# A change to a kernel

A Trainium2 kernel in raw Bass. Each change is traced through the code before it is run; then its result is given, and at the end why.

## The inputs

From the reference program:

~~~python
kernel_name = 'mk_flamingo_gated_d4_seqx_r8_d970b9'
~~~

The reference program's inputs, by name, type and shape:

~~~text
x: float32 [4, 256, 256]
ctx_512: float32 [4, 256, 64]
g_xattn: float32 [4]
g_ffn: float32 [4]
L0_xattn_Wq: float32 [64, 64]
L0_xattn_Wk: float32 [64, 64]
L0_xattn_gamma_raw: float32 []
L0_ffn_gate_w: float32 [16, 256]
L0_ffn_w13: float32 [16, 352, 256]
L0_ffn_w2: float32 [16, 256, 176]
L0_ffn_sw13: float32 [704, 256]
L0_ffn_sw2: float32 [256, 352]
L1_xattn_Wq: float32 [2048, 256]
L1_xattn_w_kc_q: float32 [16, 128, 192]
L1_xattn_w_kc_kv: float32 [16, 128, 64]
L1_xattn_W_qr: float32 [16, 192, 64]
L1_xattn_W_kr: float32 [16, 64, 64]
L1_xattn_Wo: float32 [256, 2048]
L1_ffn_w1: float32 [704, 256]
L1_ffn_w2: float32 [704, 256]
L1_ffn_w3: float32 [256, 704]
L2_xattn_Wc: float32 [256, 256]
L2_xattn_bc: float32 [256]
L2_ffn_W_base: float32 [256, 256]
L2_ffn_b_base: float32 [256]
L2_ffn_W_router: float32 [8, 256]
L2_ffn_A_w: float32 [8, 8, 256]
L2_ffn_B_w: float32 [8, 256, 8]
L3_xattn_Wq: float32 [256, 256]
L3_xattn_Wkv_expand: float32 [512, 64]
L3_xattn_Wout: float32 [256, 256]
L3_ffn_Wr: float32 [256, 8]
L3_ffn_br: float32 [8]
L3_ffn_Wd: float32 [8, 256, 16]
L3_ffn_bd: float32 [8, 16]
L3_ffn_Wu: float32 [8, 16, 256]
L3_ffn_bu: float32 [8, 256]
~~~

## The kernel

This version passes the check below. Parts that the changes do not touch are left out, as marked.

~~~python
from contextlib import ExitStack
import concourse.bass as bass
from concourse import mybir
F32 = mybir.dt.float32
BF16 = mybir.dt.bfloat16
ACT = mybir.ActivationFunctionType
ALU = mybir.AluOpType
AX = mybir.AxisListType.X
P = 128
NB = 4
S = 256
D = 256
TILES = NB * S // P
NH = 16
DC = 64
TOPK = int(S * 0.3)
E0, I0, K0 = 16, 176, 6
# ... lines 18 to 23 stand in the diff
E2, R2 = 8, 8
E3, R3 = 8, 16
LOW = -3.0e38
BONUS = 3.0 * (1.0 - 1.0 / 625.0)
# ... lines 28 to 37 stand in the diff
}
def front(phase, b):
    if phase == "latent":
# ... lines 41 to 46 left out
def attention_fills(phase):
# ... lines 48 to 50 left out
    order = sum(front(phase, 0), [])
# ... lines 52 to 61 left out
    for b in range(NB):
# ... lines 63 to 83 left out
        if ahead:
            order.append((7, "max", b + 1, 0))
            if not stacked:
                order.append((7, "turn", b + 1, 0))
        if stacked:
# ... lines 89 to 97 stand in the diff
                banks[bank].append((phase, what, b, k))
        else:
            for bank, n in FILLS[phase].items():
                banks[bank] += [(phase, b, k) for b in range(NB) for k in range(n)]
    return banks
BANK_FILLS = all_fills()
def fills_before(phase, bank):
    for n, key in enumerate(BANK_FILLS[bank]):
        if key[0] in PHASES[PHASES.index(phase):]:
            return n
    return len(BANK_FILLS[bank])
def fill(phase, bank, b, k):
    return fills_before(phase, bank) + b * FILLS[phase][bank] + k + 1
def fill_at(phase, what, b, k=0):
    for bank, keys in BANK_FILLS.items():
        if (phase, what, b, k) in keys:
            return bank, keys.index((phase, what, b, k)) + 1
    raise KeyError((phase, what, b, k))
def build(nc, a, out):
    with ExitStack() as ctx:
        def sb(name, shape, dt=F32):
            return ctx.enter_context(nc.sbuf_tensor(name, shape, dt))
        def sem(name):
            return ctx.enter_context(nc.semaphore(name))
        PS = ctx.enter_context(nc.psum_tensor("PS", [P, 8, 512], F32))
        X = sb("X", [P, TILES, D])
# ... lines 124 to 131 left out
        ident = sb("ident", [P, P])
        identb = sb("identb", [P, P], BF16)
        ones = sb("ones", [P, P])
# ... lines 135 to 138 left out
        W_g = sb("W_g", [P, 2, F0])
        W_u = sb("W_u", [P, 2, F0])
        W_d = sb("W_d", [P, CH0, D])
        W_r = sb("W_r", [P, 2, E0])
        sel_e = sb("sel_e", [3 * PART, F0], BF16)
# ... lines 144 to 147 left out
        CT = [sb(f"CT{p}", [3 * PART, S], BF16) for p in range(2)]
# ... lines 149 to 158 left out
        NW = sb("NW", [P, 2, NH * DC])
        PM = sb("PM", [P, NH // 2, D])
# ... lines 161 to 164 left out
        def areas(flat, start):
            at = [start]
            def cut(parts, *shape):
                n = 1
                for x in shape:
                    n *= x
                v = flat[0:parts, at[0]:at[0] + n]
                at[0] += n
                assert at[0] <= flat.shape[1]
                if len(shape) == 2:
                    return v.rearrange("p (a b) -> p a b", a=shape[0])
                if len(shape) == 3:
                    return v.rearrange("p (a b c) -> p a b c", a=shape[0], b=shape[1])
                return v
            return cut
        arena = sb("arena", [P, 8992])
        FG = NH // 4
        fold_w = []
# ... lines 183 to 186 left out
        W_d_flat = W_d[:, :, :].rearrange("p a b -> p (a b)")
        cut = areas(arena, 0)
# ... lines 189 to 194 left out
        cut = areas(arena, 0)
        VB = [cut(P, 2, 512) for _ in range(2)]
        cut = areas(arena, 4096 + 2048)
        OTN, OTR = cut(P, 4, S), cut(P, 4, S)
# ... lines 199 to 213 stand in the diff
                n *= x
            v = cut(parts, n // 2).bitcast(BF16)
# ... lines 216 to 218 left out
        cut = areas(W_d_flat, 0)
# ... lines 220 to 222 left out
        cut = areas(mlp_w, 0)
        KS = [half(cut, ALL_ROWS, NH, S) for _ in range(2)]
        NM3, RM = sb("NM3", [NH, 3, S], BF16), sb("RM", [NH, S])
        cut = areas(W_g[:, :, :].rearrange("p a b -> p (a b)"), 0)
# ... lines 227 to 233 left out
        cut = areas(W_u[:, :, :].rearrange("p a b -> p (a b)"), 0)
# ... lines 235 to 243 left out
        sel_den = sb("sel_den", [P, P])
        maskS = sb("maskS", [P, P], BF16)
# ... lines 246 to 252 stand in the diff
        HW = sb("HW", [P, 2, P])
        HWT = sb("HWT", [P, S])
# ... lines 255 to 259 left out
        filled = [sem(f"bank_filled{k}") for k in range(8)]
        drained = [sem(f"bank_drained{k}") for k in range(8)]
        consts_set = sem("consts_set")
        ident_ready = sem("ident_ready")
# ... lines 264 to 270 stand in the diff
        stored = sem("stored")
        v_step = sem("v_step")
# ... lines 273 to 291 stand in the diff
        exp_ready = sem("exp_ready")
        block = ctx.enter_context(nc.Block())
        def pairs(eng, body):
            with eng.Fori(0, NB // 2) as j:
                for p in range(2):
                    body(j * 2 + p, p, (j * 2 + 1) if p == 0 else (j * -2 + 2))
# ... lines 298 to 301 left out
        def _(sp):
            xv = a["x"].rearrange("(t p) d -> p t d", p=P)
            sp.dma_start(ctxT[0:DC, :], a["ctxT"]).then_inc(first_loaded, 16)
            sp.dma_start(wqk0[:, :, :], a["wqk0"]).then_inc(first_loaded, 16)
            sp.dma_start(ident[:, :], a["ident"]).then_inc(first_loaded, 16)
            sp.dma_start(gates[:, :], a["gates"]).then_inc(first_loaded, 16)
            sp.dma_start(X[:, :, :], xv).then_inc(first_loaded, 16)
            def fold_group(n):
# ... lines 310 to 338 stand in the diff
                              (wb_2, "wb_2"), (ra_2, "ra_2"), (bt_2, "bt_2"),
                              (biasb_2, "biasb_2"), (wq_3, "wq_3"), (wk_3, "wk_3"), (wv_3, "wv_3"),
# ... lines 341 to 343 left out
                sp.dma_start(dst, a[name]).then_inc(late_loaded, 16)
            def place_max(phase):
                for b in range(NB):
                    if phase == "latent":
                        bank, value = fill_at(phase, "max", b)
                        sp.wait_ge(drained[bank], value)
                        sp.dma_start(qT1[b % 2][DC:DC + 1, :, :], NMT).then_inc(max_placed, 16)
                        continue
                    sp.wait_ge(max_split, b + 1 + (NB if phase == "causal" else 0))
                    for part in range(3):
                        row = ROWS + part
                        sp.dma_start(QS[b % 2][row:row + 1, :, :], NM3[:, part, :]).then_inc(max_placed, 16)
            place_max("latent")
            sp.wait_ge(filled[6], fill("ternary", 6, NB - 1, 0))
            for p in range(2):
                sp.dma_start(KS[p][ROWS:ALL_ROWS, :, :], a["key_ones"]).then_inc(ones_set, 16)
# ... lines 360 to 362 left out
            for b in range(NB):
                sp.wait_ge(drained[6], fill("adapter", 6, b, 0))
                sp.dma_start(ov[:, 2 * b:2 * b + 2, :], X[:, 2 * b:2 * b + 2, :]).then_inc(stored, 16)
            sp.wait_ge(stored, 16 * NB)
        LATE = 16 * 18
        @block.gpsimd
        def _(pool):
            def rstd(n, first=False):
                pool.wait_ge(mv_ready, n + 1)
                if not first:
                    pool.wait_ge(xn_ready, n)
                pool.tensor_tensor(RS[:, :], MV[:, :, 1], eps[:, :], ALU.add).then_inc(g_step, 1)
# ... lines 375 to 390 stand in the diff
            def rotate(b):
                p = b % 2
                if b >= 2:
                    bank, value = fill_at("latent", "y", b - 2)
# ... lines 395 to 401 left out
                pool.tensor_tensor(v2, ctxNs[:, 2 * b:2 * b + 2, :], rn[1], ALU.mult).then_inc(kv_ready, 1)
                pool.wait_ge(kv_ready, n + 1)
                pool.tensor_tensor(r3[:, :], ctxT[0:DC, s], ropeT[:, 0, :], ALU.mult)
                pool.tensor_tensor(r4[:, :], ctxTs[:, s], ropeT[:, 1, :], ALU.mult).then_inc(kv_ready, 1)
                pool.wait_ge(kv_ready, n + 2)
                pool.tensor_tensor(VV[p][:, :, DC:2 * DC], v1, v2, ALU.add).then_inc(kv_ready, 1)
                pool.wait_ge(kv_ready, n + 3)
                pool.tensor_tensor(KR[p][0:DC, :], r3[:, :], r4[:, :], ALU.add).then_inc(kv_ready, 1)
# ... lines 410 to 418 left out
            pool.wait_ge(thr_ready, 1)
            for k, (w, c) in enumerate(((w12[:, 0:2, :], 0), (w12[:, 2:4, :], 1), (w3[:, 0:5, :], 2),
# ... lines 421 to 424 left out
                pool.tensor_scalar(less[0:parts, 0:n], wf, thr[0:parts, 1, c:c + 1], None, ALU.is_lt) \
                    .then_inc(ternary_ready, 1)
                pool.tensor_scalar(wf, wf, thr[0:parts, 0, c:c + 1], None, ALU.is_gt) \
                    .then_inc(ternary_ready, 1)
                pool.wait_ge(ternary_ready, 3 * k + 2)
                pool.tensor_tensor(wf, wf, less[0:parts, 0:n], ALU.subtract).then_inc(ternary_ready, 1)
                pool.wait_ge(ternary_ready, 3 * k + 3)
# ... lines 432 to 440 left out
        def _(act):
            act.wait_ge(first_loaded, 16 * N_FIRST)
            act.activation(TG[:, 0:8], gates[:, 0:8], ACT.Tanh)
            act.activation(TG[:, 8:9], gates[:, 8:9], ACT.Tanh, scale=0.5).then_inc(gates_ready, 1)
            act.activation(identb[:, :], ident[:, :], ACT.Copy).then_inc(ident_ready, 1)
            for k in range(2):
                act.wait_ge(qk_filled, k + 1)
                act.activation(qk0[:, k, :], PS[0:DC, 4 + 2 * k:6 + 2 * k, :].rearrange("p a b -> p (a b)"),
# ... lines 449 to 479 stand in the diff
                                          bias=NMAX[:, i:i + 1], accum_out=Z[:, i:i + 1])
                last.then_inc(drained[7], 1)
                for c in range(PAIRS0):
                    g = c % 2
                    act.wait_ge(filled[g], fill("moe", g, b, c // 2))
                    if c >= 2:
                        act.wait_ge(drained[g], fill("moe", g, b, c // 2 - 1))
                    else:
                        act.wait_ge(drained[g], fill("moe", g, b, -1))
                    if c == PAIRS0 - 1:
                        act.activation(tanh_g[0:F0 % P, g, 0:S], PS[0:F0 % P, g, 0:S], ACT.Tanh, scale=0.5) \
                            .then_inc(tanh_ready, 1)
                    else:
# ... lines 493 to 509 stand in the diff
                             (qT1[b % 2][0:DC, 2 * i + 1, :], PS[DC:P, i % 2, 0:S]))
            def turned_and_max(phase, b, turn_first):
                if turn_first:
                    xt_out(fill_at(phase, "turn", b)[1], (b + 1) % 2)
# ... lines 514 to 527 left out
            for b in range(NB):
                if b < NB - 1:
                    latent_queries(b + 1)
                for hp in range(NH // 2):
# ... lines 532 to 534 left out
                    if hp >= 2:
                        act.wait_ge(filled[6], fill_at("latent", "o", b, hp - 2)[1])
# ... lines 537 to 542 left out
            def ternary(b, p, nb):
                for k in range(CH1):
                    m = min(P, H1 - k * P)
                    act.wait_ge(filled[k % 3], fill("ternary", k % 3, b, k // 3))
                    if k >= 2:
                        act.wait_ge(drained[(k - 2) % 3], fill("ternary", (k - 2) % 3, b, (k - 2) // 3))
                    else:
                        act.wait_ge(drained[(k + 1) % 3], fill("ternary", (k + 1) % 3, b, -1))
# ... lines 551 to 617 left out
        def _(dve):
            done = [0, 0]
            parts = [0]
            def part():
                k = parts[0] % 4
                parts[0] += 1
                dve.memset(carrier[:, k:k + 1], 0.0)
            def start(at_):
                done[0], done[1] = at_, 0
            def link(ins):
                ins.then_inc(v_step, 1)
                done[1] += 1
                dve.wait_ge(v_step, done[0] + done[1])
            def loop(name, body, count):
                base = v_total[0]
                def one(b, p, nb):
                    start(base + b * count)
                    body(b, p, nb)
                    assert done[1] == count, (name, done[1])
                pairs(dve, one)
                v_total[0] = base + NB * count
                start(v_total[0])
            v_total = [0]
            def stats(b):
                link(dve.bn_stats(BN[:, 0, :], X[:, b * 2, :]))
                link(dve.bn_stats(BN[:, 1, :], X[:, b * 2 + 1, :]))
                part()
                dve.bn_aggr(MV[:, 0, :], BN[:, 0, :])
                dve.bn_aggr(MV[:, 1, :], BN[:, 1, :]).then_inc(mv_ready, 1)
            def normalise(n, b, used):
                dve.wait_ge(rstd_ready, n + 1)
                if used is not None:
                    dve.wait_ge(filled[7], used)
                for i in range(2):
                    last = dve.tensor_scalar(XN[:, i, :], X[:, b * 2 + i, :], MV[:, i, 0:1], RS[:, i:i + 1],
                                             ALU.subtract, ALU.mult)
                last.then_inc(xn_ready, 1)
            def prepare_stats(phase, b, nb):
                stats(nb)
            def prepare_norm(phase, b, nb):
                normalise(pre_no(phase, b) + NB, nb, fill(phase, 7, b, -1))
            def add_residual(phase, b, k, gate):
                dve.wait_ge(filled[6], fill(phase, 6, b, k))
                xb = X[:, bass.ds(b * 2, 2), :]
                dve.scalar_tensor_tensor(xb, PS[:, 6, :].rearrange("p (a d) -> p a d", a=2), gate, xb,
                                         ALU.mult, ALU.add).then_inc(drained[6], 1)
                dve.wait_ge(drained[6], fill(phase, 6, b, k))
# ... lines 665 to 673 left out
            link(dve.tensor_scalar(CA[:, 2:3], TG[:, 8:9], -0.5, 0.5, ALU.mult, ALU.add))
            link(dve.tensor_tensor(CA[:, 0:1], CA[:, 2:3], TG[:, 0:1], ALU.mult))
            link(dve.tensor_scalar(CA[:, 3:4], TG[:, 8:9], 0.125, 0.125, ALU.mult, ALU.add))
            link(dve.tensor_tensor(CA[:, 1:2], CA[:, 3:4], TG[:, 0:1], ALU.mult))
# ... lines 678 to 744 stand in the diff
                link(dve.tensor_tensor(CM[:, :, 0:E0], SC[:, :, 0:E0], REP[:, :, 0:E0], ALU.subtract))
                link(dve.tensor_reduce(SU[:, :], CM[:, :, 0:E0], AX, ALU.add))
                link(dve.tensor_scalar(SU[:, :], SU[:, :], 1e-20, None, ALU.add))
# ... lines 748 to 757 left out
                for c in range(PAIRS0):
# ... lines 759 to 762 left out
                    dve.scalar_tensor_tensor(gated[0:m, 0:n], tanh_g[0:m, g, 0:n], 1.0, PS[0:m, g, 0:n],
                                             ALU.add, ALU.mult).then_inc(drained[g], 1)
                    dve.wait_ge(drained[g], fill("moe", g, b, c // 2))
                    dve.wait_ge(filled[2 + g], fill("moe", 2 + g, b, c // 2))
                    dve.tensor_tensor(hidden[0:m, 0:n], gated[0:m, 0:n], PS[0:m, 2 + g, 0:n], ALU.mult) \
                        .then_inc(drained[2 + g], 1)
                    dve.wait_ge(drained[2 + g], fill("moe", 2 + g, b, c // 2))
                    dve.wait_ge(filled[4 + g], fill("moe", 4 + g, b, c // 2))
                    if c >= 2:
# ... lines 772 to 790 stand in the diff
                v_total[0] = done[0] + done[1]
                start(v_total[0])
            def prepare_next(phase, b, counted=False):
                nb = (b + 1) % NB
# ... lines 795 to 799 left out
            def output(phase, b, gate):
                bank, value = fill_at(phase, "y", b)
                dve.wait_ge(filled[bank], value)
                xb = X[:, 2 * b:2 * b + 2, :]
                dve.scalar_tensor_tensor(xb, PS[:, bank, :].rearrange("p (a d) -> p a d", a=2), gate, xb,
                                         ALU.mult, ALU.add).then_inc(drained[bank], 1)
                dve.wait_ge(drained[bank], value)
            def maximum(phase, b, h):
                bank, value = fill_at(phase, "s", b, h)
                if h == 0:
                    dve.wait_ge(filled[7], fill_at(phase, "max", b - 1)[1] if b else fills_before(phase, 7))
# ... lines 811 to 818 left out
            def divide(b, hp):
# ... lines 820 to 822 left out
                dve.tensor_tensor(OT1[:, hp, :], OT1[:, hp, :], RD[:, hp % 2, :], ALU.mult).then_inc(divided, 1)
# ... lines 824 to 839 left out
            def ternary(b, p, nb):
                dve.wait_ge(filled[6], fill("ternary", 6, b, -1))
                for k in range(CH1):
                    m = min(P, H1 - k * P)
                    dve.wait_ge(tanh1_ready, b * CH1 + k + 1)
# ... lines 845 to 954 left out
            for b in range(NB):
                start(v_total[0])
                dve.wait_ge(filled[0], fill("adapter", 0, b, 0))
# ... lines 958 to 960 left out
                dve.tensor_reduce(NMAX[:, :], LG[:, :, 0:E3], AX, ALU.max, negate=True).then_inc(nmax_ready, 1)
# ... lines 962 to 990 left out
        def _(pe):
            mm = pe.matmul
# ... lines 993 to 1003 left out
            for b in range(NB):
                for i in range(2):
# ... lines 1006 to 1049 stand in the diff
                    pe.wait_ge(drained[7], drain)
                for c in range(2):
                    for i in range(2):
                        last = pe.transpose(PS[:, 7, c * S + i * P:c * S + (i + 1) * P],
                                            XN[:, i, c * P:(c + 1) * P], ident[:, :])
                last.then_inc(filled[7], 1)
            def prepare(phase, b):
                k = FILLS[phase][7] - 1
# ... lines 1058 to 1070 stand in the diff
                                  start=c == 0, stop=c == 1)
                last.then_inc(filled[7], 1)
                def chunks(c):
# ... lines 1074 to 1091 left out
                def down(c):
                    k = 4 + c % 2
                    pe.wait_ge(drained[k], fill("moe", k, b, c // 2))
                    if c == 0:
                        pe.wait_ge(down_loaded, 16 * 2)
                        free("moe", 6, b, 0)
                    for f, e, f0, m in chunks(c):
                        for i in range(2):
                            last = mm(PS[:, 6, i * D:(i + 1) * D], H[0:m, c % 2, e, i * P:(i + 1) * P],
                                      W_d[0:m, f, :], start=f == 0 and i == 0, stop=f == CH0 - 1,
# ... lines 1102 to 1132 stand in the diff
                    pe.wait_ge(drained[bank], value)
                bank = begin(phase, "max", b)
                for i in range(2):
                    last = pe.transpose(PS[0:NH, bank, i * P:(i + 1) * P], NM[:, i, :], ident[:, :])
                last.then_inc(filled[bank], 1)
            def turned_next(phase, b):
                bank, value = fill_at(phase, "turn", b)
                turn(pre_no(phase, b) + NB, value - 1, None)
            def xt_there(phase, b):
                if b == 0:
# ... lines 1143 to 1149 stand in the diff
                    bank = begin("latent", "q", b, i)
                    for c in range(2):
                        last = mm(PS[:, bank, 0:S], NW[:, c, i * P:(i + 1) * P], XT[b % 2][:, c, :],
# ... lines 1153 to 1238 left out
            def attention(phase):
# ... lines 1240 to 1262 left out
                def stacked(b, n, kind):
                    done = 2 * b + (2 * NB if causal else 0)
# ... lines 1265 to 1433 left out
def kernel(**inputs):
# ... lines 1435 to 1463 left out
    arrays["wq1"] = groups(g["L1_xattn_Wq"].reshape(NH, P, D)).transpose(0, 2, 1, 3)
    arrays["wkq1T"] = groups(g["L1_xattn_w_kc_q"]).reshape(4, 4, P, 2, 96).transpose(0, 4, 3, 1, 2)
    arrays["wqr1T"] = groups(g["L1_xattn_W_qr"]).transpose(0, 3, 1, 2)
    arrays["wkr1T"] = groups(g["L1_xattn_W_kr"]).transpose(0, 3, 1, 2)
    arrays["wkv1"] = groups(g["L1_xattn_w_kc_kv"]).transpose(0, 2, 1, 3)
    arrays["wo1T"] = groups(g["L1_xattn_Wo"].T.reshape(NH, P, D)).transpose(0, 2, 1, 3)
# ... lines 1470 to 1476 left out
    w12 = np.concatenate([chunked(g["L1_ffn_w1"].T), chunked(g["L1_ffn_w2"].T)], axis=1)
    arrays["w12"], arrays["w3T"] = w12, g["L1_ffn_w3"].T
    def slots(rows, cols=0):
# ... lines 1480 to 1495 left out
        for block, part in enumerate(pairings[keys]):
# ... lines 1497 to 1531 left out
~~~

## The check

Each version is built for the chip and then run in the instruction-level simulator with its race detector on. The run must end, and the outputs must be finite and agree with the reference within bounds. A version can fail by a data race, a semaphore race, a deadlock, NaN or inf, wrong values, a read of memory that it has not written, or a refusal by the build. The simulator fills memory that was never written with NaN and refuses most reads of bytes that still belong to an earlier tile.

## Change 1, to the kernel above

~~~diff
--- before.py
+++ after.py
@@ -18,6 +18,7 @@
 F0 = E0 * I0 + 2 * I0
 CH0 = -(-F0 // P)
 PAIRS0 = -(-CH0 // 2)
+SLICE0 = 4 * 2 * P
 PART = E0 + 1
 H1 = 704
 CH1 = -(-H1 // P)
@@ -28,10 +29,14 @@
 KEY_HEADS = {"grouped": 4, "causal": NH}
 ROWS = 6 * 16
 ALL_ROWS = ROWS + 3
+FOLD_AT = 3
+ROUNDS_AT = {1: (0, 1), 2: (2, 3), 3: (4, 5), 4: (6,), 5: (7,), 6: (8,), 7: (9,)}
+GRAPH_AT = 9
+TURN_AT = 11
 PHASES = ["moe", "latent", "ternary", "grouped", "lora", "causal", "adapter"]
 ATTENTIONS = ("latent", "grouped", "causal")
 FILLS = {
-    "moe": {0: 7, 1: 6, 2: 7, 3: 6, 4: 7, 5: 6, 6: 1, 7: 3},
+    "moe": {0: 7, 1: 6, 2: 7, 3: 6, 4: 7, 5: 6, 6: 1},
     "ternary": {0: 2, 1: 2, 2: 2, 6: 1, 7: 1},
     "lora": {0: 1, 1: 1, 6: 1, 7: 1},
     "adapter": {0: 1, 1: 1, 6: 1, 7: 1},
@@ -89,9 +94,19 @@
             order += [(7, "den", b, 2)] + projected + [(7, "den", b, 3)]
         order.append((6 if stacked else 7, "y", b, 0))
     return order
+def moe_fills():
+    order = [("fold", 0, k) for k in range(4)] + [("graph", 0, 0), ("turn", -1, 0)]
+    for b in range(NB):
+        order += [("router", b, 0), ("combine", b, 0)]
+        if b + 1 < NB:
+            order += [("fold", b + 1, k) for k in range(4)] + [("graph", b + 1, 0)]
+        else:
+            order.append(("abs", 0, 0))
+        order.append(("turn", b, 0))
+    return [("moe",) + key for key in order]
 def all_fills():
     banks = {k: ["start"] for k in range(8)}
-    banks[7].append("first")
+    banks[7] += moe_fills()
     for phase in PHASES:
         if phase in ATTENTIONS:
             for bank, what, b, k in attention_fills(phase):
@@ -199,15 +214,12 @@
         fold_b = sb("fold_b", [96, 4, 2, DC])
         fold_c = sb("fold_c", [P, 4, DC])
         wqk0 = sb("wqk0", [DC, 2, DC])
-        cut = areas(W_d[:, :, :].rearrange("p a b -> p (a b)"), 0)
-        sim = [cut(P, 2, S) for _ in range(2)]
-        sg = [cut(P, 2, S) for _ in range(2)]
-        work = cut(P, 2, S)
-        AM = [cut(P, 2, S) for _ in range(2)]
-        qk0 = cut(DC, 2, NB * S)
-        S2 = cut(P, 2, S)
+        qk0 = areas(W_d_flat, 0)(DC, 2, NB * S)
+        mlp_w = sb("mlp_w", [P, 4 * H1 + CH1 * D])
+        cut = areas(mlp_w, 0)
+        sim = [cut(P, 2, S) for _ in range(NB)]
+        sg, work, AM, S2 = cut(P, 2, S), cut(P, 2, S), cut(P, 2, S), cut(P, 2, S)
         g8 = sb("g8", [P, 2, 8])
-        mlp_w = sb("mlp_w", [P, 4 * H1 + CH1 * D])
         def half(cut, parts, *shape):
             n = 1
             for x in shape:
@@ -246,7 +258,7 @@
         maskT = sb("maskT", [P, P], BF16)
         cut = areas(mlp_w, 0)
         w12, w3 = cut(P, 4, H1), cut(P, CH1, D)
-        absum = sb("absum", [P, 4])
+        absum, mean_w = sb("absum", [P, 4]), sb("mean_w", [P, 4])
         thr = sb("thr", [P, 2, 3])
         less = mlp_tmp[:, 0:2 * H1]
         HD = areas(arena, 0)(P, CH1, S)
@@ -264,7 +276,8 @@
         first_loaded = sem("first_loaded")
         fold_loaded = [sem(f"fold_loaded{n}") for n in range(2)]
         down_loaded = sem("down_loaded")
-        expert_loaded = sem("expert_loaded")
+        router_loaded = sem("router_loaded")
+        expert_loaded = [sem(f"expert_loaded{k}") for k in range(3)]
         rope_loaded = sem("rope_loaded")
         mlp_loaded = sem("mlp_loaded")
         late_loaded = sem("late_loaded")
@@ -273,19 +286,16 @@
         g_step = sem("g_step")
         gates_ready = sem("gates_ready")
         qk_filled, qk_copied = sem("qk_filled"), sem("qk_copied")
-        sim_filled, sim_scaled = sem("sim_filled"), sem("sim_scaled")
+        sim_filled, sim_scaled, sg_ready = sem("sim_filled"), sem("sim_scaled"), sem("sg_ready")
         masked = sem("masked")
-        turned = sem("turned")
         graph_added = sem("graph_added")
-        fold_filled, fold_copied = sem("fold_filled"), sem("fold_copied")
         mv_ready, rstd_ready, xn_ready = sem("mv_ready"), sem("rstd_ready"), sem("xn_ready")
         nmax_ready, comb_ready = sem("nmax_ready"), sem("comb_ready")
         tanh_ready, h_used = sem("tanh_ready"), sem("h_used")
         kv_ready = sem("kv_ready")
         max_placed, max_split = sem("max_placed"), sem("max_split")
         parts_ready, ones_set = sem("parts_ready"), sem("ones_set")
-        abs_ready, abs_summed, thr_ready, ternary_ready = \
-            sem("abs_ready"), sem("abs_summed"), sem("thr_ready"), sem("ternary_ready")
+        abs_ready, thr_ready, ternary_ready = sem("abs_ready"), sem("thr_ready"), sem("ternary_ready")
         tanh1_ready = sem("tanh1_ready")
         probs_used = sem("probs_used")
         norm_ready, divided = sem("norm_ready"), sem("divided")
@@ -310,29 +320,34 @@
                 for dst, name in zip(fold_w[n % 2], ("wq1", "wkq1T", "wqr1T", "wkr1T", "wkv1", "wo1T")):
                     sp.dma_start(dst, a[name][n]).then_inc(fold_loaded[n % 2], 16)
             fold_group(0)
+            sp.dma_start(W_r[:, :, :], a["w_r0"]).then_inc(router_loaded, 16)
+            sp.dma_start(sel_e[:, :], a["sel_e"]).then_inc(router_loaded, 16)
+            for k in range(3):
+                cols = slice(k * SLICE0, (k + 1) * SLICE0 if k < 2 else F0)
+                sp.dma_start(W_g[:, :, cols], a["w_g0"][:, :, cols]).then_inc(expert_loaded[k], 16)
+                sp.dma_start(W_u[:, :, cols], a["w_u0"][:, :, cols]).then_inc(expert_loaded[k], 16)
+                if k == 0:
+                    sp.wait_ge(sim_filled, 1)
+                    full = F0 // P
+                    sp.dma_start(W_d[:, 0:full, :], a["w_d0"][0:full * P, :].rearrange("(c p) d -> p c d", p=P)) \
+                        .then_inc(down_loaded, 16)
+                    sp.dma_start(W_d[0:F0 - full * P, full, :], a["w_d0"][full * P:F0, :]) \
+                        .then_inc(down_loaded, 16)
             fold_group(1)
-            sp.dma_start(W_r[:, :, :], a["w_r0"]).then_inc(expert_loaded, 16)
-            sp.dma_start(sel_e[:, :], a["sel_e"]).then_inc(expert_loaded, 16)
-            sp.dma_start(W_g[:, :, :], a["w_g0"]).then_inc(expert_loaded, 16)
-            sp.dma_start(W_u[:, :, :], a["w_u0"]).then_inc(expert_loaded, 16)
-            for n in range(2, FG):
-                sp.wait_ge(fold_filled, 4 * (n - 2) + 4)
-                fold_group(n)
             sp.dma_start(ctxN[:, :, :], a["ctx"].rearrange("(t p) d -> p t d", p=P)).then_inc(rope_loaded, 16)
             sp.dma_start(ctxNs[:, :, :], a["ctx_swapped"].rearrange("(t p) d -> p t d", p=P)) \
                 .then_inc(rope_loaded, 16)
             sp.dma_start(ropeN[:, :, :, :], a["ropeN"]).then_inc(rope_loaded, 16)
             sp.dma_start(ropeT[:, :, :], a["ropeT"]).then_inc(rope_loaded, 16)
+            for n in range(2, FG):
+                sp.wait_ge(filled[7], fill_at("moe", "fold", n - 2, 3)[1])
+                fold_group(n)
+            sp.wait_ge(graph_added, NB)
             sp.dma_start(w12[:, :, :], a["w12"]).then_inc(mlp_loaded, 16)
             full = H1 // P
             sp.dma_start(w3[:, 0:full, :], a["w3T"][0:full * P, :].rearrange("(c p) d -> p c d", p=P)) \
                 .then_inc(mlp_loaded, 16)
             sp.dma_start(w3[0:H1 - full * P, full, :], a["w3T"][full * P:H1, :]).then_inc(mlp_loaded, 16)
-            sp.wait_ge(graph_added, NB)
-            full = F0 // P
-            sp.dma_start(W_d[:, 0:full, :], a["w_d0"][0:full * P, :].rearrange("(c p) d -> p c d", p=P)) \
-                .then_inc(down_loaded, 16)
-            sp.dma_start(W_d[0:F0 - full * P, full, :], a["w_d0"][full * P:F0, :]).then_inc(down_loaded, 16)
             sp.wait_ge(filled[6], fill("moe", 6, NB - 1, 0))
             sp.dma_start(ctxTs, a["ctxT_swapped"]).then_inc(rope_loaded, 16)
             for dst, name in ((stack, "stack"), (wv_2, "sel_v2"), (wo_2, "wo_2"),
@@ -375,16 +390,14 @@
                 pool.wait_ge(g_step, n + 1)
                 pool.tensor_tensor(RS[:, :], RS[:, :], neg_half[:, :], ALU.pow).then_inc(rstd_ready, 1)
             pool.wait_ge(consts_set, 1)
-            def graph(b, p, nb):
-                rstd(b, first=True)
-            pairs(pool, graph)
-            rstd(NB)
+            rstd(0, first=True)
+            for n in range(1, 2 * NB + 1):
+                rstd(n)
             BASE = NB
             def prepare(phase):
                 def body(b, p, nb):
                     rstd(pre_no(phase, b) + BASE)
                 return body
-            pairs(pool, prepare("moe"))
             pool.wait_ge(rope_loaded, 16 * 5)
             pool.wait_ge(first_loaded, 16 * N_FIRST)
             pool.wait_ge(consts_set, 1)
@@ -449,31 +462,35 @@
                                ACT.Copy).then_inc(qk_copied, 1)
             act.wait_ge(sim_filled, 1)
             for b in range(NB):
-                p = b % 2
-                if b >= 2:
-                    act.wait_ge(graph_added, b - 1)
-                src = PS[:, b, :].rearrange("p (a b) -> p a b", a=2)
-                act.activation(sim[p], src, ACT.Copy, scale=0.0625)
-                act.activation(sg[p], src, ACT.Tanh, scale=0.03125).then_inc(sim_scaled, 1)
-                n = 4 * b
-                act.wait_ge(fold_filled, n + 1)
-                act.activation(fold_b[:, :, :, :], PS[0:96, 6, :].rearrange("p (h c d) -> p h c d", h=4, c=2),
-                               ACT.Copy).then_inc(fold_copied, 1)
-                act.wait_ge(fold_filled, n + 2)
-                act.activation(fold_c[:, :, :], PS[:, 7, 0:4 * DC].rearrange("p (h d) -> p h d", h=4),
-                               ACT.Copy).then_inc(fold_copied, 1)
-                act.wait_ge(fold_filled, n + 3)
-                act.activation(NW[:, :, n * DC:(n + 4) * DC], PS[:, 6, :].rearrange("p (c n) -> p c n", c=2),
-                               ACT.Copy).then_inc(fold_copied, 1)
-                act.wait_ge(fold_filled, n + 4)
-                act.activation(PM[:, 2 * b:2 * b + 2, :], PS[:, 7, :].rearrange("p (h d) -> p h d", h=2),
-                               ACT.Copy).then_inc(fold_copied, 1)
+                act.activation(sim[b], PS[:, b, :].rearrange("p (a b) -> p a b", a=2), ACT.Copy, scale=0.0625) \
+                    .then_inc(sim_scaled, 1)
+            def edge_gates(b):
+                act.wait_ge(sim_scaled, b + 1)
+                if b:
+                    act.wait_ge(masked, b)
+                act.activation(sg, sim[b], ACT.Tanh, scale=0.5).then_inc(sg_ready, 1)
+            def evacuate(phase, what, b, k, *copies):
+                bank, value = fill_at(phase, what, b, k)
+                act.wait_ge(filled[bank], value)
+                for dst, src in copies:
+                    last = act.activation(dst, src, ACT.Copy)
+                last.then_inc(drained[bank], 1)
+            def fold_out(n, k):
+                dst, src = [(fold_b[:, :, :, :], PS[0:96, 7, :].rearrange("p (h c d) -> p h c d", h=4, c=2)),
+                            (fold_c[:, :, :], PS[:, 7, 0:4 * DC].rearrange("p (h d) -> p h d", h=4)),
+                            (NW[:, :, 4 * n * DC:(4 * n + 4) * DC], PS[:, 7, :].rearrange("p (c n) -> p c n", c=2)),
+                            (PM[:, 2 * n:2 * n + 2, :], PS[:, 7, :].rearrange("p (h d) -> p h d", h=2))][k]
+                evacuate("moe", "fold", n, k, (dst, src))
+            edge_gates(0)
+            for k in range(4):
+                fold_out(0, k)
             def xt_out(value, p):
                 act.wait_ge(filled[7], value)
                 act.activation(XT[p][:, :, :], PS[:, 7, :].rearrange("p (c s) -> p c s", c=2), ACT.Copy) \
                     .then_inc(drained[7], 1)
-            xt_out(fills_before("moe", 7), 0)
-            def moe(b, p, nb):
+            xt_out(fill_at("moe", "turn", -1)[1], 0)
+            for b in range(NB):
+                p = b % 2
                 act.wait_ge(nmax_ready, b + 1)
                 for i in range(2):
                     last = act.activation(EX[:, i, :], PS[:, 7, i * E0:(i + 1) * E0], ACT.Exp,
@@ -493,17 +510,14 @@
                         act.activation(tanh_g[:, g, :], PS[:, g, :], ACT.Tanh, scale=0.5) \
                             .then_inc(tanh_ready, 1)
                     if c == 1:
-                        act.wait_ge(filled[7], fill("moe", 7, b, 1))
-                        act.activation(CT[p][:, :], PS[0:3 * PART, 7, 0:P].bitcast(BF16), ACT.Copy) \
-                            .then_inc(drained[7], 1)
-                xt_out(fill("moe", 7, b, 2), 1 - p)
-            pairs(act, moe)
-            def evacuate(phase, what, b, k, *copies):
-                bank, value = fill_at(phase, what, b, k)
-                act.wait_ge(filled[bank], value)
-                for dst, src in copies:
-                    last = act.activation(dst, src, ACT.Copy)
-                last.then_inc(drained[bank], 1)
+                        evacuate("moe", "combine", b, 0, (CT[p][:, :], PS[0:3 * PART, 7, 0:P].bitcast(BF16)))
+                    if b + 1 < NB:
+                        if c == 2:
+                            edge_gates(b + 1)
+                        if FOLD_AT <= c < FOLD_AT + 4:
+                            fold_out(b + 1, c - FOLD_AT)
+                    if c == TURN_AT:
+                        xt_out(fill_at("moe", "turn", b)[1], 1 - p)
             def latent_queries(b):
                 for i in range(NH // 2):
                     evacuate("latent", "q", b, i, (qT1[b % 2][0:DC, 2 * i, :], PS[0:DC, i % 2, 0:S]),
@@ -678,67 +692,81 @@
             link(dve.tensor_scalar(CA[:, 2:3], TG[:, 5:6], 0.5, None, ALU.mult))
             v_total[0] = 5
             rounds = (TOPK - 1) // 8
-            def graph(b, p, nb):
-                stats(b)
-                dve.wait_ge(sim_scaled, b + 1)
-                n = 0
-                for r in range(rounds + 1):
-                    cur = sim[p] if r == 0 else work
-                    part()
+            def graph_round(b, r):
+                if r == 0:
+                    dve.wait_ge(sim_scaled, b + 1)
+                cur = sim[b] if r == 0 else work
+                for i in range(2):
+                    last = dve.max(g8[:, i, :], cur[:, i, :])
+                link(last)
+                if r < rounds:
                     for i in range(2):
-                        last = dve.max(g8[:, i, :], cur[:, i, :])
+                        last = dve.match_replace(work[:, i, :], g8[:, i, :], cur[:, i, :], LOW)
                     link(last)
-                    if r < rounds:
-                        part()
-                        for i in range(2):
-                            last = dve.match_replace(work[:, i, :], g8[:, i, :], cur[:, i, :], LOW)
-                        link(last)
-                link(dve.tensor_scalar(sg[p], sg[p], 1.0, None, ALU.add))
+            def graph_mask(b):
+                dve.wait_ge(sg_ready, b + 1)
+                link(dve.tensor_scalar(sg, sg, 1.0, None, ALU.add))
                 kth = (TOPK - 1) % 8
                 for i in range(2):
-                    last = dve.scalar_tensor_tensor(AM[p][:, i, :], sim[p][:, i, :], g8[:, i, kth:kth + 1],
-                                                    sg[p][:, i, :], ALU.is_ge, ALU.mult)
+                    last = dve.scalar_tensor_tensor(AM[:, i, :], sim[b][:, i, :], g8[:, i, kth:kth + 1],
+                                                    sg[:, i, :], ALU.is_ge, ALU.mult)
                 last.then_inc(masked, 1)
-                normalise(b, b, None)
-                dve.wait_ge(xn_ready, b + 1)
-                xb = X[:, bass.ds(b * 2, 2), :]
+                dve.wait_ge(masked, b + 1)
+            def graph_norm(b):
+                normalise(2 * b, b, fill_at("moe", "turn", b - 2)[1] if b else None)
+                dve.wait_ge(xn_ready, 2 * b + 1)
+                xb = X[:, 2 * b:2 * b + 2, :]
                 link(dve.scalar_tensor_tensor(xb, XN[:, :, :], CA[:, 0:1], xb, ALU.mult, ALU.add))
-                dve.wait_ge(masked, b + 1)
-                dve.wait_ge(turned, b + 1)
-                link(dve.tensor_tensor(S2, AM[p], PS[:, 4 + p, :].rearrange("p (a s) -> p a s", a=2),
-                                       ALU.add))
+            def graph_add(b):
+                bank, value = fill_at("moe", "graph", b)
+                dve.wait_ge(filled[bank], value)
+                dve.tensor_tensor(S2, AM, PS[:, bank, :].rearrange("p (a s) -> p a s", a=2), ALU.add) \
+                    .then_inc(drained[bank], 1)
+                dve.wait_ge(drained[bank], value)
+                xb = X[:, 2 * b:2 * b + 2, :]
                 dve.scalar_tensor_tensor(xb, S2, CA[:, 1:2], xb, ALU.mult, ALU.add).then_inc(graph_added, 1)
                 dve.wait_ge(graph_added, b + 1)
-            loop("graph", graph, 2 + 2 * rounds + 1 + 1 + 2)
+            start(v_total[0])
             stats(0)
-            normalise(NB, 0, None)
-            dve.wait_ge(mlp_loaded, 16 * 3)
-            link(dve.memset(absum[:, :], 0.0))
-            dve.tensor_reduce(absum[:, 0:1], w12[:, 0:2, :].rearrange("p a b -> p (a b)"), AX, ALU.add,
-                              apply_absolute_value=True)
-            dve.tensor_reduce(absum[:, 1:2], w12[:, 2:4, :].rearrange("p a b -> p (a b)"), AX, ALU.add,
-                              apply_absolute_value=True)
-            dve.tensor_reduce(absum[:, 2:3], w3[:, 0:5, :].rearrange("p a b -> p (a b)"), AX, ALU.add,
-                              apply_absolute_value=True)
-            dve.tensor_reduce(absum[0:H1 - 5 * P, 3:4], w3[0:H1 - 5 * P, 5, :], AX, ALU.add,
-                              apply_absolute_value=True).then_inc(abs_ready, 1)
-            v_total[0] = done[0] + done[1]
+            for r in range(rounds + 1):
+                graph_round(0, r)
+            graph_mask(0)
+            graph_norm(0)
+            graph_add(0)
+            stats(0)
+            normalise(1, 0, None)
             dve.wait_ge(consts_set, 1)
-            def moe(b, p, nb):
-                dve.wait_ge(filled[7], fill("moe", 7, b, 0))
+            def weight_sums():
+                dve.wait_ge(mlp_loaded, 16 * 3)
+                link(dve.memset(absum[:, :], 0.0))
+                for k, w in enumerate((w12[:, 0:2, :], w12[:, 2:4, :], w3[:, 0:5, :])):
+                    dve.tensor_reduce(absum[:, k:k + 1], w.rearrange("p a b -> p (a b)"), AX, ALU.add,
+                                      apply_absolute_value=True)
+                dve.tensor_reduce(absum[0:H1 - 5 * P, 3:4], w3[0:H1 - 5 * P, 5, :], AX, ALU.add,
+                                  apply_absolute_value=True).then_inc(abs_ready, 1)
+            def thresholds():
+                bank, value = fill_at("moe", "abs", 0)
+                dve.wait_ge(filled[bank], value)
+                dve.tensor_copy(mean_w[:, :], PS[:, bank, 0:4]).then_inc(drained[bank], 1)
+                dve.wait_ge(drained[bank], value)
+                link(dve.tensor_tensor(mean_w[:, 2:3], mean_w[:, 2:3], mean_w[:, 3:4], ALU.add))
+                link(dve.tensor_scalar(mean_w[:, 0:3], mean_w[:, 0:3], 1.0 / (H1 * D), 1e-8, ALU.mult, ALU.add))
+                dve.tensor_scalar(thr[:, 0, :], mean_w[:, 0:3], 0.5, None, ALU.mult)
+                dve.tensor_scalar(thr[:, 1, :], mean_w[:, 0:3], -0.5, None, ALU.mult).then_inc(thr_ready, 1)
+            for b in range(NB):
+                bank, value = fill_at("moe", "router", b)
+                dve.wait_ge(filled[bank], value)
                 dve.tensor_reduce(NMAX[:, :], PS[:, 7, 0:2 * E0].rearrange("p (a e) -> p a e", a=2), AX, ALU.max,
                                   negate=True).then_inc(nmax_ready, 1)
-                dve.wait_ge(drained[7], fill("moe", 7, b, 0))
+                dve.wait_ge(drained[bank], value)
                 link(dve.reciprocal(RZ[:, :], Z[:, :]))
                 for i in range(2):
                     last = dve.tensor_scalar(SC[:, i, 0:E0], EX[:, i, :], RZ[:, i:i + 1], None, ALU.mult)
                 link(last)
-                part()
                 for i in range(2):
                     last = dve.max(T8[:, i, :], SC[:, i, 0:E0])
                 link(last)
                 link(dve.memset(T8[:, :, K0:8], LOW))
-                part()
                 for i in range(2):
                     last = dve.match_replace(REP[:, i, :], T8[:, i, :], SC[:, i, :], 0.0)
                 link(last)
@@ -772,19 +800,29 @@
                         dve.wait_ge(h_used, b * (PAIRS0 - 1) + c - 1)
                     dve.tensor_tensor(H[0:m, g, :, :].rearrange("p a s -> p (a s)")[:, 0:n], hidden[0:m, 0:n],
                                       PS[0:m, 4 + g, 0:n], ALU.mult).then_inc(drained[4 + g], 1)
-                    if c == 8:
-                        prepare_stats("moe", b, nb)
-                    if c == 10:
-                        prepare_norm("moe", b, nb)
+                    if b + 1 < NB:
+                        if c == 0:
+                            stats(b + 1)
+                        for r in ROUNDS_AT.get(c, ()):
+                            graph_round(b + 1, r)
+                        if c == 4:
+                            graph_norm(b + 1)
+                        if c == 7:
+                            graph_mask(b + 1)
+                        if c == GRAPH_AT - 1:
+                            graph_add(b + 1)
+                    else:
+                        if c == 2:
+                            weight_sums()
+                        if c == GRAPH_AT - 1:
+                            thresholds()
+                    if c == GRAPH_AT - 1:
+                        stats((b + 1) % NB)
+                    if c == GRAPH_AT:
+                        normalise(2 * b + 3 if b + 1 < NB else 2 * NB, (b + 1) % NB,
+                                  fill_at("moe", "turn", b - 1)[1])
                 add_residual("moe", b, 0, TG[:, 4:5])
-            loop("moe", moe, 15)
-            dve.wait_ge(abs_summed, 1)
-            link(dve.tensor_copy(less[:, 0:4], PS[:, 7, 0:4]))
-            link(dve.tensor_tensor(less[:, 2:3], less[:, 2:3], less[:, 3:4], ALU.add))
-            link(dve.tensor_scalar(less[:, 0:3], less[:, 0:3], 1.0 / (H1 * D), 1e-8, ALU.mult, ALU.add))
-            link(dve.tensor_scalar(thr[:, 0, :], less[:, 0:3], 0.5, None, ALU.mult))
-            dve.tensor_scalar(thr[:, 1, :], less[:, 0:3], -0.5, None, ALU.mult).then_inc(thr_ready, 1)
-            v_total[0] += 4
+            v_total[0] = done[0] + done[1]
             def sequence():
                 start(v_total[0])
             def sequence_end():
@@ -1006,44 +1044,40 @@
                     last = mm(PS[:, b, i * S:(i + 1) * S], qk0[:, 0, (2 * b + i) * P:(2 * b + i + 1) * P],
                               qk0[:, 1, b * S:(b + 1) * S], start=True, stop=True)
             last.then_inc(sim_filled, 1)
-            for b in range(NB):
-                n = 4 * b
-                wq1, wkq1T, wqr1T, wkr1T, wkv1, wo1T = fold_w[b % 2]
-                pe.wait_ge(fold_loaded[b % 2], 16 * 6 * (b // 2 + 1))
-                if b:
-                    pe.wait_ge(fold_copied, n)
+            def begin(phase, what, b, k=0):
+                bank, value = fill_at(phase, what, b, k)
+                pe.wait_ge(drained[bank], value - 1)
+                return bank
+            def fold(n, k):
+                wq1, wkq1T, wqr1T, wkr1T, wkv1, wo1T = fold_w[n % 2]
+                if k == 0:
+                    pe.wait_ge(fold_loaded[n % 2], 16 * 6 * (n // 2 + 1))
+                begin("moe", "fold", n, k)
                 for h in range(4):
+                    if k == 3:
+                        q = DC * (h % 2)
+                        last = mm(PS[q:q + DC, 7, (h // 2) * S:(h // 2 + 1) * S], wkv1[:, h, :],
+                                  wo1T[:, h, :], start=True, stop=True)
+                        continue
                     for c in range(2):
-                        last = mm(PS[0:96, 6, (h * 2 + c) * DC:(h * 2 + c + 1) * DC],
-                                  wqr1T[:, h, c * 96:(c + 1) * 96], wkr1T[:, h, :],
-                                  start=True, stop=True)
-                last.then_inc(fold_filled, 1)
-                pe.wait_ge(fold_copied, n + 1)
-                for h in range(4):
-                    for c in range(2):
-                        last = mm(PS[:, 7, h * DC:(h + 1) * DC], wkq1T[:, c, h, :], fold_b[:, h, c, :],
-                                  start=c == 0, stop=c == 1)
-                last.then_inc(fold_filled, 1)
-                pe.wait_ge(fold_copied, n + 2)
-                for h in range(4):
-                    for c in range(2):
-                        last = mm(PS[:, 6, c * S + h * DC:c * S + (h + 1) * DC],
-                                  wq1[:, h, c * P:(c + 1) * P], fold_c[:, h, :], start=True, stop=True)
-                last.then_inc(fold_filled, 1)
-                for h in range(4):
-                    q = DC * (h % 2)
-                    last = mm(PS[q:q + DC, 7, (h // 2) * S:(h // 2 + 1) * S], wkv1[:, h, :],
-                              wo1T[:, h, :], start=True, stop=True)
-                last.then_inc(fold_filled, 1)
+                        if k == 0:
+                            last = mm(PS[0:96, 7, (h * 2 + c) * DC:(h * 2 + c + 1) * DC],
+                                      wqr1T[:, h, c * 96:(c + 1) * 96], wkr1T[:, h, :], start=True, stop=True)
+                        elif k == 1:
+                            last = mm(PS[:, 7, h * DC:(h + 1) * DC], wkq1T[:, c, h, :], fold_b[:, h, c, :],
+                                      start=c == 0, stop=c == 1)
+                        else:
+                            last = mm(PS[:, 7, c * S + h * DC:c * S + (h + 1) * DC],
+                                      wq1[:, h, c * P:(c + 1) * P], fold_c[:, h, :], start=True, stop=True)
+                last.then_inc(filled[7], 1)
+            def graph_turn(b):
                 pe.wait_ge(masked, b + 1)
-                if b >= 2:
-                    pe.wait_ge(graph_added, b - 1)
-                p = b % 2
+                bank = begin("moe", "graph", b)
                 for m in range(2):
                     for i in range(2):
-                        last = pe.transpose(PS[:, 4 + p, m * S + i * P:m * S + (i + 1) * P],
-                                            AM[p][:, i, m * P:(m + 1) * P], ident[:, :])
-                last.then_inc(turned, 1)
+                        last = pe.transpose(PS[:, bank, m * S + i * P:m * S + (i + 1) * P],
+                                            AM[:, i, m * P:(m + 1) * P], ident[:, :])
+                last.then_inc(filled[bank], 1)
             def turn(n, drain, value):
                 pe.wait_ge(xn_ready, n + 1)
                 if drain is not None:
@@ -1058,13 +1092,16 @@
                 turn(pre_no(phase, b) + NB, fill(phase, 7, b, k - 1), None)
             def free(phase, k, b, n):
                 pe.wait_ge(drained[k], fill(phase, k, b, n - 1))
-            pe.wait_ge(fold_copied, 16)
-            turn(NB, None, None)
-            pe.wait_ge(graph_added, NB)
-            pe.wait_ge(expert_loaded, 16 * 4)
+            for k in range(4):
+                fold(0, k)
+            graph_turn(0)
+            turn(1, fill_at("moe", "graph", 0)[1], None)
+            pe.wait_ge(sim_scaled, NB)
+            pe.wait_ge(router_loaded, 16 * 2)
             pe.wait_ge(ident_ready, 1)
-            def moe(b, p, nb):
-                free("moe", 7, b, 0)
+            for b in range(NB):
+                p = b % 2
+                begin("moe", "router", b)
                 for i in range(2):
                     for c in range(2):
                         last = mm(PS[:, 7, i * E0:(i + 1) * E0], XT[p][:, c, i * P:(i + 1) * P], W_r[:, c, :],
@@ -1102,31 +1139,36 @@
                                       skip_group_check=True)
                     last.then_inc(h_used if c < PAIRS0 - 1 else filled[6], 1)
                 for c in range(PAIRS0):
+                    if b == 0 and c % 4 == 0 and c < 12:
+                        pe.wait_ge(expert_loaded[c // 4], 16 * 2)
                     up(c)
                     if c == 1:
                         pe.wait_ge(comb_ready, b + 1)
-                        free("moe", 7, b, 1)
+                        begin("moe", "combine", b)
                         turned_w = PS[:, 7, 0:P].bitcast(BF16)
                         for i in range(2):
                             last = pe.transpose(turned_w[:, i * P:(i + 1) * P], C3[:, i, :], identb[:, :])
                         last.then_inc(filled[7], 1)
-                        pe.wait_ge(drained[7], fill("moe", 7, b, 1))
+                        bank, value = fill_at("moe", "combine", b)
+                        pe.wait_ge(drained[bank], value)
                     if c >= 1:
                         weights(c - 1)
                     if c >= 2:
                         down(c - 2)
+                    if b + 1 < NB and FOLD_AT <= c < FOLD_AT + 4:
+                        fold(b + 1, c - FOLD_AT)
+                    if c == GRAPH_AT and b + 1 < NB:
+                        graph_turn(b + 1)
+                    elif c == GRAPH_AT:
+                        pe.wait_ge(abs_ready, 1)
+                        bank = begin("moe", "abs", 0)
+                        mm(PS[:, bank, 0:4], ones[:, :], absum[:, :], start=True, stop=True) \
+                            .then_inc(filled[bank], 1)
+                    if c == TURN_AT:
+                        turn(2 * b + 3 if b + 1 < NB else 2 * NB, fill_at("moe", "turn", b)[1] - 1, None)
                 weights(PAIRS0 - 1)
                 down(PAIRS0 - 2)
-                prepare("moe", b)
                 down(PAIRS0 - 1)
-            pairs(pe, moe)
-            pe.wait_ge(abs_ready, 1)
-            pe.wait_ge(drained[7], fills_before("latent", 7))
-            mm(PS[:, 7, 0:4], ones[:, :], absum[:, :], start=True, stop=True).then_inc(abs_summed, 1)
-            def begin(phase, what, b, k=0):
-                bank, value = fill_at(phase, what, b, k)
-                pe.wait_ge(drained[bank], value - 1)
-                return bank
             def turned_max(phase, b):
                 for h in (NH - 2, NH - 1):
                     bank, value = fill_at(phase, "s", b, h)
@@ -1143,7 +1185,6 @@
                     pe.wait_ge(drained[7], fills_before(phase, 7))
                 else:
                     pe.wait_ge(drained[7], fill_at(phase, "turn", b - 1)[1])
-            pe.wait_ge(thr_ready, 1)
             def latent_queries(b):
                 xt_there("latent", b)
                 for i in range(NH // 2):
~~~

### Trace

**Step 1, the diff in order.**
- Constants: `SLICE0 = 1024`, slot numbers `FOLD_AT`, `ROUNDS_AT`, `GRAPH_AT`, `TURN_AT`. `FILLS["moe"]` loses bank 7.
- `moe_fills()` lists bank 7 by name after "start".
- Buffers: `qk0` stays in `W_d`; `sim` (now four), `sg`, `work`, `AM`, `S2` move into `mlp_w`; `mean_w` is new.
- Semaphores: `expert_loaded` becomes `router_loaded` plus three; `sg_ready` is added; `turned`, `fold_filled`, `fold_copied`, `abs_summed` go.
- SP: sliced expert loads, `W_d` after `sim_filled`, later folds after bank 7 fills, `w12`/`w3` after `graph_added`.
- Pool: nine unrolled `rstd` calls.
- ACT: `edge_gates`, `evacuate`, `fold_out` inside an unrolled moe loop.
- DVE: the graph split into pieces placed by `c`; `weight_sums` and `thresholds` in the last batch; several `part()` calls dropped.
- PE: `fold`, `graph_turn`, abs and `turn` placed inside the moe loop; the `thr_ready` wait dropped.

**Step 2, bank 7 numbering.** A key's value is its index plus one: start 1, fold 0 is 2–5, graph 0 is 6, turn −1 is 7. Batch 0 has router 8, combine 9, fold 1 at 10–13, graph 1 at 14, turn 0 at 15. Batch 1 covers 16–23 and batch 2 covers 24–31. Batch 3 has router 32, combine 33, abs 34, turn 35. `fills_before("latent", 7)` is 35, which is what `xt_there` asks for at `b == 0`. The "start" increment lies in lines left out; no removed line contained it.

**Step 3, does the issue order on PE and the drainers match that list?** PE, batch 0: router, combine at `c == 1`, folds at `c` 3–6, `graph_turn(1)` at 9, `turn` at 11. ACT drains router (EX), combine at 1, folds at 3–6, turn at 11; DVE drains the graph. One increment each: 8, 9, 10–13, 14, 15, in order. In batch 3 abs replaces graph and no fold is issued, giving 32–35. Every `begin` waits for `value - 1`, and `turn` receives 14 for batch 0, 34 for batch 3. So no two engines meet in bank 7: the router's DVE read precedes the ACT read through `nmax_ready`.

**Step 4, can DVE and PE wait on each other?** DVE at the end of `c == 8` runs `graph_add(b + 1)`, waiting for a fill that PE issues in iteration 9. Before it, PE performs `up(9)`, `weights(8)` and `down(7)`. DVE's own product at `c == 8` needs `weights(8)`, which precedes `graph_turn`. `down(7)` waits for the product of `c == 7`, already finished. `up` and `weights` bodies are partly left out; reuse of two banks per stage gives dependence on `c` 7 and 6. `graph_turn` needs `masked`, produced at DVE `c == 7`, and 13 drains, the last from ACT at `c == 6`. No cycle follows.

**Step 5, rounds and mask.** `TOPK` is 76, `rounds = 75 // 8 = 9`, so rounds 0–9. `ROUNDS_AT` covers 0,1 / 2,3 / 4,5 / 6 / 7 / 8 / 9 at `c` 1–7. At `c == 7` round 9 precedes `graph_mask`, and `kth = 3`. `graph_mask` waits for `sg_ready` of `b + 2`, set by ACT at `c == 2`, whose `masked` wait refers to the previous mask. The gate scale is 0.0625 × 0.5 = 0.03125, as before. With one `AM`, the next mask follows the preceding `graph_add`, which waited for the transposes that read it.

**Step 6, normalisation numbering.** DVE issues n = 0, 1, then (2,3), (4,5), (6,7), and finally 8. The stats precede each: two at first, one at `c == 0` and one at `c == 8` in batches 0–2, one at `c == 8` in batch 3: nine. Pool runs 0 through 8, each after the first waiting for `xn_ready` n. The old total was NB + 1 + NB = 9, so later `pre_no` numbers still fit. Could `XN` be overwritten before its transpose? `graph_norm(b + 1)` waits for `turn` of `b - 1`: in batch 0 that is value 7, exactly the reader of n = 1. `normalise(3, ...)` at `c == 9` rewrites `XN` after the linked residual read.

**Step 7, the memory moves.** `mlp_w` holds 4 × 704 + 6 × 256 = 4352 floats; the new areas take 8 × 512 = 4096. `w12` and `w3` overwrite them only after `sp.wait_ge(graph_added, NB)`; the fourth increment is on the last read of `S2`, after `sim`, `sg` and `AM` are dead. `qk0` needs 2048 of 6400 floats, and `W_d` loads after `sim_filled`, on the last matmul reading it. Slices are 0–1024, 1024–2048 and 2048–3168; PE waits at `c` 0, 4, 8, whose columns start at 0, 1024, 2048. Five semaphores go and five come. `mean_w` adds 16 bytes.

**Step 8, fold buffers and SP.** Group 2 reloads `fold_w[0]` after fold(0,3) completes, group 3 after fold(1,3). PE waits 96 or 192 per parity. The SP order is sim, folds, `graph_added` 4 (in batch 2); DVE needs `mlp_loaded` in batch 3, so that resolves. The context loads now precede groups 2 and 3; their placement is left out, but the old issue already overlapped those groups in flight.

**Step 9, moe banks and removed waits.** Banks 0–3 held similarity results; PE now waits for `sim_scaled` 4, after every ACT copy out. Folds no longer touch bank 6, transposes no longer touch 4 and 5. The dropped `thr_ready` wait guarded the abs read of bank 7; `drained[7]` at 34 now does so. Could Pool write `less` before moe ends, as `thr_ready` now comes sooner? Pool first needs `rope_loaded` 80, whose fifth load follows the last bank 6 fill, so expert scratch is finished.

**Step 10, dropped `part()` calls and links.** The links remain, and the Trainium skill's VectorE page asks for a semaphore between a same-engine write and its read; `link(last)` after each max and match_replace supplies that. Values start at 5 and accumulate through `done`, with `v_total[0] = done[0] + done[1]` at the end; the thresholds' links are counted. The purpose of `carrier` is not printed; it writes nothing the results use.

**Step 11, ACT buffers.** `XT[1 - p]` is rewritten at `c == 11`, after a later PE fill than the previous batch's reads. `fold_b` and `fold_c` are rewritten only after the next fill, behind their PE readers; PSUM writes land in issue order by the skill's PSUM page. These copies read PSUM on ACT, which is legal.

**Step 12, weighing.** No fault was established. The riskiest access is DVE's read of bank 7 in `graph_add` while PE moves toward `turn`; `drained[bank]` at 14 closes it. Remaining doubt lies in hidden lines, chiefly the "start" increments and the role of `part()`. The forecast is a pass.

Verdict before the run: it passes the check (chance of passing: 82 in 100).

### Result

The version passed the check.

## Why change 1 passed

A near version read memory that it had not written, or went out of bounds:

~~~text
RuntimeError: Attempt to read data for sbuf tensor W_g (id: 23) accessed memory that's uninitialized
~~~

From that version to this one:

~~~diff
--- before.py
+++ after.py
@@ -324,5 +324,5 @@
             sp.dma_start(sel_e[:, :], a["sel_e"]).then_inc(router_loaded, 16)
             for k in range(3):
-                cols = slice(k * SLICE0, min((k + 1) * SLICE0, F0))
+                cols = slice(k * SLICE0, (k + 1) * SLICE0 if k < 2 else F0)
                 sp.dma_start(W_g[:, :, cols], a["w_g0"][:, :, cols]).then_inc(expert_loaded[k], 16)
                 sp.dma_start(W_u[:, :, cols], a["w_u0"][:, :, cols]).then_inc(expert_loaded[k], 16)
~~~

The weight load is now cut into three slices, and the easiest place to break it is the end of the last one. `E0, I0, K0 = 16, 176, 6` gives `F0` = 16·176 + 2·176 = 3168, while `SLICE0 = 4 * 2 * P` is 1024, so three full slices end at 3072. `CH0` is 25 and `PAIRS0` is 13. The pair `c == 12` therefore holds a single chunk of 96 columns, 3072 to 3168.

This version ends the third slice with `(k + 1) * SLICE0 if k < 2 else F0`, so it loads 2048 to 3168. The near version used `min((k + 1) * SLICE0, F0)`, which is min(3072, 3168) = 3072 at `k` = 2. That left 96 columns of `W_g`, and of `W_u`, unwritten. The message names `W_g` and uninitialized memory. The reader is likely the last `up`, whose body is left out.

No separate wait covers `c == 12`, because `if b == 0 and c % 4 == 0 and c < 12` stops at `c == 8`. The wait there on `expert_loaded[2]` reaches 32 only after both third-slice loads, so the longer slice covers it. Later batches follow in PE order. The rule that a version can fail by a read of memory that it has not written comes from the check and the message.

The trace in hindsight. The forecast was right. Step 7 decided it: it put the slices at "0–1024, 1024–2048 and 2048–3168" and matched them to the waits at `c` 0, 4 and 8. It did not mention that `c == 12` relies on the wait at `c == 8`. 

Step 2's "start" increment, step 4's `up` and `weights` bodies, and step 8's placement of the context buffers rested on left-out lines. Step 10's words that `carrier` "writes nothing the results use" were a guess, since parts of the kernel are left out. The pass settles, in the simulator, the doubts about the start increments and the dropped `part()` calls; on the chip these are not run.

To carry over. When one whole-tensor load is split into fixed-size slices, compute the end of the last slice against the true width, and check that the last consumer without its own wait is covered by an earlier one.
